# A change to a kernel

A Trainium2 kernel in raw Bass. Each change is traced through the code before it is run; then its result is given, and at the end why.

## The inputs

The reference program's inputs, by name, type and shape:

~~~text
x: float32 [4, 1024, 1024]
ctx_2048: float32 [4, 1024, 1024]
g_xattn: float32 [1]
g_ffn: float32 [1]
L0_xattn_Wq: float32 [1024, 1024]
L0_xattn_bq: float32 [1024]
L0_xattn_Wk: float32 [1024, 1024]
L0_xattn_bk: float32 [1024]
L0_xattn_Wv: float32 [1024, 1024]
L0_xattn_bv: float32 [1024]
L0_xattn_Wo: float32 [1024, 1024]
L0_xattn_bo: float32 [1024]
L0_ffn_w_gate: float32 [1024, 64]
L0_ffn_w_shared_up: float32 [1024, 512]
L0_ffn_w_shared_down: float32 [256, 1024]
L0_ffn_w_up: float32 [64, 1024, 256]
L0_ffn_w_down: float32 [64, 128, 1024]
~~~

## The kernel

This version passes the check below. Parts that the changes do not touch are left out, as marked.

~~~python
from contextlib import ExitStack
import concourse.bass as bass
from concourse import mybir
F32 = mybir.dt.float32
F16 = mybir.dt.float16
BF16 = mybir.dt.bfloat16
I32 = mybir.dt.int32
U32 = mybir.dt.uint32
ALU = mybir.AluOpType
ACT = mybir.ActivationFunctionType
AX_X = mybir.AxisListType.X
P = 128
N = 4096
D = 1024
H = 16
HD = D // H
KC = D // P
EPS = 1e-5
SCALE = 64.0
NEG = -1e30
BLK = 256
NBLK = N // BLK
TOK = P // H
QUAD = 4
PEELED = 3
NQ = BLK // (TOK * QUAD)
NT = N // P
E = 64
TOPK = 6
CAP = 512
TPE = CAP // P
HR = 128
HS = 256
class Step:
    def __init__(self, base, register=None, factor=0):
        self.base, self.register, self.factor = base, register, factor
    def plus(self, n):
        return Step(self.base + n, self.register, self.factor)
    def half(self):
        return Step(self.base // 2, self.register, self.factor // 2)
    def times(self, per, extra=0):
        n = self.base * per + extra
        return max(n, 0) if self.register is None else self.register * (self.factor * per) + n
# ... lines 44 to 49 stand in the diff
    for q, s in enumerate(SLOT):
        for stage, lag in (("weighted", 4), ("turned", 3), ("values", 1), ("scores", 0)):
# ... lines 52 to 58 stand in the diff
            return ctx.enter_context(nc.sbuf_tensor(name, shape, dt))
        def ps(name, shape, dt=F32):
# ... lines 61 to 68 stand in the diff
        xt_hi = sb("xt_hi", [P, KC, BLK], F16)
        xt_lo = sb("xt_lo", [P, KC, BLK], F16)
        ct_hi = sb("ct_hi", [P, KC, BLK], F16)
        ct_lo = sb("ct_lo", [P, KC, BLK], F16)
        qkv = sb("qkv", [P, 2, 3, P, H], F32)
        probs = sb("probs", [P, 2, QUAD, P], F32)
        probs_t = sb("probs_t", [P, 2, QUAD, P], F32)
        values = sb("values", [P, 2, QUAD, HD], F32)
# ... lines 77 to 80 left out
        rstd = sb("rstd", [P, 2], F32)
        power = sb("power", [P, 1], F32)
# ... lines 83 to 90 stand in the diff
        probs_ps = ps("probs_ps", [P, QUAD, P])
# ... lines 92 to 97 stand in the diff
        consts_made = sem("consts_made")
        x_landed = sem("x_landed")
# ... lines 100 to 105 left out
        x_turned = sem("x_turned")
        xt_hi_made = sem("xt_hi_made")
        xt_lo_made = sem("xt_lo_made")
        ct_hi_made = sem("ct_hi_made")
        ct_made = sem("ct_made")
        projected = sem("projected")
# ... lines 112 to 117 stand in the diff
        probs_made = sem("probs_made")
        probs_turned = sem("probs_turned")
        probs_kept = sem("probs_kept")
        values_turned = sem("values_turned")
        values_kept = sem("values_kept")
        attn_made = sem("attn_made")
# ... lines 124 to 129 stand in the diff
            for b in range(1, PEELED):
                step(Step(b), True, True, True)
            with eng.Fori(0, (NBLK - 1 - PEELED) // 2) as j:
                for r in range(2):
                    step(Step(PEELED + r, j, 2), True, True, True)
            step(Step(NBLK - 1), True, True, False)
            step(Step(NBLK), False, True, False)
        with nc.Block() as block:
            @block.sync
            def _(sp):
                sp.dma_start(bias[:], b_qkv).then_inc(bias_landed, 16)
                def load_x(b):
                    sp.wait_ge(x_turned, b.times(2))
                    sp.sem_inc(apart, 1)
                    sp.dma_start(x_in[:], x[bass.ds(b.times(BLK), BLK), :].rearrange("(a p) d -> p a d", p=P)
                                 ).then_inc(x_landed, 16)
                def load_ctx(b):
                    sp.wait_ge(ct_made, b.times(1))
                    sp.sem_inc(apart, 1)
                    sp.dma_start(c_in[:], ctx_t[:, bass.ds(b.times(BLK), BLK)].rearrange("(k p) t -> p k t", p=P)
                                 ).then_inc(c_landed, 16)
                def store(b):
                    sp.wait_ge(attn_kept, b.times(NQ, NQ))
                    sp.sem_inc(apart, 1)
                    par = b.base % 2
                    sp.dma_start(attn_dram[bass.ds(b.times(P), P), :],
# ... lines 156 to 170 stand in the diff
                for par in range(2):
                    sp.wait_ge(attn_stored[par], 16 * NBLK // 2)
# ... lines 173 to 190 stand in the diff
                    pool.tensor_scalar(veps[:, t:t + 1], moments[:, t, 1:2], EPS, None, ALU.add).then_inc(veps_made, 1)
                    pool.wait_ge(veps_made, b.times(2, t + 1))
                    pool.sem_inc(apart, 1)
                    pool.wait_ge(x_normed, b.times(2, t - 1))
                    pool.tensor_tensor(rstd[:, t:t + 1], veps[:, t:t + 1], power[:], ALU.pow).then_inc(rstd_made, 1)
                def split_ctx(b):
                    pool.wait_ge(ct_hi_made, b.times(1, 1))
                    pool.tensor_tensor(ct_lo[:], c_in[:], ct_hi[:], ALU.subtract).then_inc(ct_made, 1)
# ... lines 199 to 204 left out
                def first():
# ... lines 206 to 217 left out
                steps(pool, first, step)
            @block.scalar
            def _(act):
                def split_ctx(b):
# ... lines 222 to 227 stand in the diff
                    act.activation(xt_hi[:, :, t * P:(t + 1) * P], turn_ps[:], ACT.Copy).then_inc(xt_hi_made, 1)
                def keep(b, n):
                    par, part, head = b.base % 2, n // KC, 2 * (n % KC)
                    act.wait_ge(projected, b.times(CHUNKS, n + 1))
                    if n == 0:
                        act.wait_ge(attn_made, b.times(NQ, -NQ))
                    for half in range(2):
                        last = act.activation(qkv[half * HD:(half + 1) * HD, par, part, :, head],
                                              proj_ps[n % 2][0:HD, half * P:(half + 1) * P], ACT.Identity,
                                              bias=bias[0:HD, n:n + 1], scale=1.0 / SCALE)
                    last.then_inc(even_kept, 1)
                def exps(a, q):
                    act.wait_ge(max_made, a.times(NQ, q + 1))
# ... lines 241 to 247 stand in the diff
                def keep_probs(a, q):
                    act.wait_ge(probs_turned, a.times(NQ, q + 1))
# ... lines 250 to 259 stand in the diff
                def step(b, proj, attend, more):
# ... lines 261 to 268 stand in the diff
                                    exps(b.plus(-1), q)
                                if stage == "turned":
                                    keep_probs(b.plus(-1), q)
                        if more and n in TURN:
                            turn(b.plus(1), TURN.index(n))
                steps(act, first, step)
            @block.vector
            def _(dve):
                def moment(b, t):
                    dve.wait_ge(x_landed, b.times(16, 16))
                    for half in range(2):
                        last = dve.bn_stats(stats[:, t, half, :], x_in[:, t, half * 512:(half + 1) * 512])
# ... lines 281 to 289 left out
                def turn(b, t):
                    dve.wait_ge(xt_hi_made, b.times(2, t + 1))
                    dve.tensor_tensor(xt_lo[:, :, t * P:(t + 1) * P], turn_ps[:], xt_hi[:, :, t * P:(t + 1) * P],
                                      ALU.subtract).then_inc(xt_lo_made, 1)
                def keep(b, n):
                    par, part, head = b.base % 2, n // KC, 2 * (n % KC) + 1
                    dve.wait_ge(projected, b.times(CHUNKS, n + 1))
                    if n == 0:
                        dve.wait_ge(attn_made, b.times(NQ, -NQ))
                    for half in range(2):
                        last = dve.tensor_scalar(qkv[half * HD:(half + 1) * HD, par, part, :, head],
# ... lines 301 to 310 stand in the diff
                    dve.wait_ge(probs_made, a.times(NQ, q - 1))
                    dve.reciprocal(rsums[:, q % 2, :], sums[:, q % 2, :]).then_inc(rsum_made, 1)
                def keep_values(a, q):
                    dve.wait_ge(values_turned, a.times(NQ, q + 1))
                    dve.wait_ge(attn_made, a.times(NQ, q - 1))
                    dve.tensor_copy(values[:, q % 2], values_ps).then_inc(values_kept, 1)
                def keep_attn(a, q):
# ... lines 318 to 322 left out
                    for r in range(2):
                        last = dve.tensor_copy(attn[r * HD:(r + 1) * HD, par, half, :, t0:t0 + TOK * QUAD],
                                               got[:, r])
                    last.then_inc(attn_kept, 1)
                def first():
                    for t in range(2):
# ... lines 329 to 346 stand in the diff
                                    inverses(b.plus(-1), q)
# ... lines 348 to 362 left out
            def _(pe):
                def turn(b, t):
                    pe.wait_ge(x_normed, b.times(2, t + 1))
                    pe.wait_ge(xt_lo_made, b.times(2, t))
                    if b.base >= 2:
                        ahead = sum(s + 1 <= TURN[t] for s in SLOT)
                        pe.wait_ge(values_kept, b.plus(-2).times(NQ, ahead))
                    for k in range(KC):
                        last = pe.transpose(turn_ps[:, k, :], x_in[:, t, k * P:(k + 1) * P], ident[:])
                    last.then_inc(x_turned, 1)
                def project(b, n):
                    part, o = n // KC, n % KC
                    if n == 0:
# ... lines 376 to 387 stand in the diff
                    last.then_inc(projected, 1)
                def rows(q):
                    half = q % 2
                    return slice(half * HD, (half + 1) * HD)
                def group(a, part, q, g):
                    t0 = ((q // 2) * QUAD + g) * TOK
                    return qkv[rows(q), a.base % 2, part, t0:t0 + TOK, :].rearrange("d t h -> d (t h)")
                def scores(a, q):
# ... lines 396 to 408 stand in the diff
                    ahead = a.plus(2).times(2, sum(SLOT[q] + 1 > n for n in TURN))
                    pe.wait_ge(xt_lo_made, min(ahead, 2 * NBLK) if isinstance(ahead, int) else ahead)
                    pe.sem_inc(apart, 1)
                    for g in range(QUAD):
                        last = pe.transpose(values_ps[:, g, :], group(a, 2, q, g), ident[rows(q), rows(q)])
                    last.then_inc(values_turned, 1)
                def turn_probs(a, q):
                    pe.wait_ge(probs_made, a.times(NQ, q + 1))
                    pe.wait_ge(probs_kept, a.times(NQ, q))
                    for g in range(QUAD):
                        last = pe.transpose(probs_ps[:, g, :], probs[:, q % 2, g, :], ident[:])
                    last.then_inc(probs_turned, 1)
                def weigh(a, q):
                    pe.wait_ge(probs_kept, a.times(NQ, q + 1))
                    pe.wait_ge(values_kept, a.times(NQ, q + 1))
                    pe.wait_ge(attn_kept, a.times(NQ, q))
                    for g in range(QUAD):
                        last = pe.matmul(attn_ps[:, g, :], values[:, q % 2, g, :], probs_t[:, q % 2, g, :],
                                         start=True, stop=True)
                    last.then_inc(attn_made, 1)
                def first():
                    pe.wait_ge(consts_made, 5)
                    for t in range(2):
                        turn(Step(0), t)
                    pe.wait_ge(w_lo_made, CHUNKS)
                def step(b, proj, attend, more):
                    for n in range(CHUNKS):
                        if proj:
                            project(b, n)
                        if attend:
                            for stage, q in work_after(n):
                                {"scores": scores, "values": turn_values, "turned": turn_probs,
                                 "weighted": weigh}[stage](b.plus(-1), q)
# ... lines 442 to 448 stand in the diff
    with ExitStack() as ctx:
        def sb(name, shape, dt):
            return ctx.enter_context(nc.sbuf_tensor(name, shape, dt))
        def ps(name, shape, dt=F32):
            return ctx.enter_context(nc.psum_tensor(name, shape, dt))
        def sem(name):
# ... lines 455 to 461 stand in the diff
        stage_w = sb("stage_w", [P, 4, D], F32)
        bo_row = sb("bo_row", [P, D], F32)
        x_in = sb("rx_in", [P, 2, D], F32)
        a_in = sb("a_in", [P, 2, KC, P], F32)
        at = pair("at", [P, 2, KC, P])
        y = sb("y", [P, 2, D], F32)
# ... lines 468 to 503 left out
        turn_ps = ps("rturn_ps", [P, KC, P])
        up_ps = ps("up_ps", [P, 2 * HS])
        down_ps = ps("down_ps", [P, D])
# ... lines 507 to 509 left out
        consts_made = sem("consts_made")
        w_landed = [sem(f"w_landed{i}") for i in range(4)]
        w_hi_made = sem("w_hi_made")
        w_lo_made = sem("w_lo_made")
# ... lines 514 to 550 left out
        route_step = sem("route_step")
# ... lines 552 to 559 stand in the diff
        def steps(eng, first, step):
            first()
# ... lines 562 to 570 left out
        with nc.Block() as block:
            @block.sync
            def _(sp):
                def load(t):
                    par = t.base % 2
                    sp.wait_ge(y_made, t.times(1, -1))
                    sp.sem_inc(apart, 1)
                    sp.dma_start(x_in[:, par], x[bass.ds(t.times(P), P), :]).then_inc(x_landed[par], 16)
                    sp.wait_ge(at_lo_made, t.times(1, -1))
                    sp.sem_inc(apart, 1)
                    half = par
                    sp.dma_start(a_in[:, par].rearrange("p k t -> p (k t)"),
# ... lines 583 to 590 stand in the diff
                    sp.wait_ge(empty_made, 2)
                    sp.dma_start(table_dram.rearrange("(p c) o -> p (c o)", p=P),
                                 empty[:].rearrange("p c o -> p (c o)")).then_inc(table_cleared, 16)
                    sp.wait_ge(zeros_made, 1)
                    for i, spare in enumerate((rows_dram, out)):
                        sp.dma_start(spare[N:N + CAP, :].rearrange("(p a) d -> p a d", p=P),
                                     zeros[:].unsqueeze(1).broadcast_to([P, TPE, D])).then_inc(spare_cleared[i], 16)
# ... lines 598 to 834 left out
            def _(pe):
                def three(to, stationary, moving, chunks, these=None):
                    for c in these or range(chunks):
                        pe.matmul(to, stationary(0, c), moving(0, c), start=(c == 0), stop=False)
                        pe.matmul(to, stationary(0, c), moving(1, c), start=False, stop=False)
                        last = pe.matmul(to, stationary(1, c), moving(0, c), start=False, stop=(c == chunks - 1))
                    return last
                def project(t, half, these=None):
                    cols = slice(half * 512, (half + 1) * 512)
                    return three(o_ps[:, cols], lambda i, c: at[i][:, t.base % 2, c, :],
# ... lines 845 to 851 stand in the diff
                        pe.wait_ge(y_made, t.times(1))
                        project(t, 0)
                    if down_it:
# ... lines 855 to 857 left out
                        for c in range(HC):
                            last = pe.transpose(ht_ps[:, c, :], hidden[:, c * P:(c + 1) * P], ident[:])
# ... lines 860 to 902 left out
def expert_phase(nc, persistent, w_up, w_down, rows_dram, table_dram, out):
    ident, apart = persistent["ident"], persistent["apart"]
    with ExitStack() as ctx:
        def sb(name, shape, dt):
            return ctx.enter_context(nc.sbuf_tensor(name, shape, dt))
        def ps(name, shape, dt=F32):
            return ctx.enter_context(nc.psum_tensor(name, shape, dt))
        def sem(name):
            return ctx.enter_context(nc.semaphore("e_" + name))
# ... lines 912 to 915 left out
        rows = sb("rows", [P, 2 * TPE, D], F32)
        WU = KC * 2 * HR
# ... lines 918 to 920 left out
        w_hi = sb("ew_hi", [P, 2, WU + D], F16)
        w_lo = sb("ew_lo", [P, 2, WU + D], F16)
        xt_hi = sb("ext_hi", [P, 2, KC, CAP], F16)
        xt_lo = sb("ext_lo", [P, 2, KC, CAP], F16)
        gsig = sb("egsig", [P, CAP], F32)
        gated = sb("egated", [P, CAP], F32)
        hidden = sb("ehidden", [P, CAP], F32)
        h_hi = sb("h_hi", [P, 2, CAP], F16)
        h_lo = sb("h_lo", [P, 2, CAP], F16)
        outs = sb("outs", [P, TPE, D], F32)
# ... lines 931 to 942 stand in the diff
        turned = sem("turned")
        xt_hi_made = sem("xt_hi_made")
        xt_lo_made = sem("xt_lo_made")
# ... lines 946 to 952 left out
        down_made = sem("down_made")
# ... lines 954 to 959 stand in the diff
            first()
            for e in range(4):
                step(Step(e), True, e >= 1)
            with eng.Fori(0, (E - 6) // 2) as j:
# ... lines 964 to 968 left out
        with nc.Block() as block:
            @block.sync
            def _(sp):
                def load_w(e):
                    par = e.base % 2
                    for part in (UP, DOWN):
                        sp.wait_ge(w_lo_made[part], e.times(1, -1))
                        sp.sem_inc(apart, 1)
                    sp.dma_start(w_in[:, par, 0:WU].rearrange("p (k n) -> p k n", k=KC),
                                 w_up[bass.ds(e.times(D), D), :].rearrange("(k p) n -> p k n", p=P)
                                 ).then_inc(w_landed[UP][par], 16)
                    sp.dma_start(w_in[:, par, WU:WU + D], w_down[bass.ds(e.times(HR), HR), :]
                                 ).then_inc(w_landed[DOWN][par], 16)
                def first():
# ... lines 983 to 988 stand in the diff
                        load_w(e.plus(2))
                steps(sp, first, step)
            @block.gpsimd
# ... lines 992 to 999 stand in the diff
                    pool.wait_ge(index_made, e.times(1, 1))
                    pool.sem_inc(apart, 1)
                    for k in range(TPE):
# ... lines 1003 to 1009 stand in the diff
                    pool.wait_ge(right_kept, e.times(TPE, -TPE))
                    pool.sem_inc(apart, 1)
                    pool.tensor_copy(weight[:, e.base % 2, :], table[:, bass.ds(e.times(TPE), TPE), 1]
                                     ).then_inc(weight_made, 1)
                def add(e):
                    for k in range(TPE):
                        pool.wait_ge(rows_added[k], e.times(16))
                        pool.sem_inc(apart, 1)
# ... lines 1018 to 1044 left out
            def _(act):
                def split_w(e, part):
                    w = (slice(None), e.base % 2, part_cols[part])
                    act.wait_ge(w_landed[part][e.base % 2], e.half().times(16, 16))
                    if part == UP:
                        act.wait_ge(v_made, e.times(1, -1))
                    else:
                        act.wait_ge(down_made, e.times(2 * TPE, -2 * TPE))
                    act.activation(w_hi[w], w_in[w], ACT.Copy, scale=SCALE).then_inc(w_hi_made[part], 1)
                def split_h(e):
                    act.wait_ge(hidden_made, e.times(1, 1))
                    act.wait_ge(down_made, e.times(2 * TPE, -2 * TPE))
                    act.activation(h_hi[:, e.base % 2, :], hidden[:], ACT.Copy).then_inc(h_hi_made, 1)
                def turn(e, k):
# ... lines 1059 to 1065 stand in the diff
                    for k in range(TPE):
                        turn(Step(0), k)
                def step(e, up, down):
                    par = e.base % 2
                    for k in range(TPE):
                        if up and more(e, 1):
# ... lines 1072 to 1074 left out
                        if up and k == 1:
                            act.wait_ge(g_made, e.times(1, 1))
                            act.wait_ge(gated_made, e.times(1))
                            act.activation(gsig[:], g_ps[:], ACT.Sigmoid, scale=1.0 / SCALE).then_inc(gsig_made, 1)
                        if up and k == 2:
                            split_w(e, DOWN)
                    if down:
                        s = e.plus(-1)
                        for k in range(TPE):
                            act.wait_ge(down_made, s.times(2 * TPE, 2 * k + 1))
# ... lines 1085 to 1091 stand in the diff
                                split_h(e)
                    elif up:
                        split_h(e)
                steps(act, first, step)
            @block.vector
            def _(dve):
                def split_w(e, part):
                    w = (slice(None), e.base % 2, part_cols[part])
                    dve.wait_ge(w_hi_made[part], e.times(1, 1))
                    dve.scalar_tensor_tensor(w_lo[w], w_in[w], SCALE, w_hi[w], ALU.mult, ALU.subtract
                                             ).then_inc(w_lo_made[part], 1)
# ... lines 1103 to 1109 stand in the diff
                    dve.wait_ge(gated_made, e.times(1, 1))
                    dve.wait_ge(h_lo_made, e.times(1))
                    dve.tensor_tensor(hidden[:], gated[:], v_ps[:], ALU.mult).then_inc(hidden_made, 1)
                def split_h(e):
                    dve.wait_ge(h_hi_made, e.times(1, 1))
                    dve.tensor_tensor(h_lo[:, e.base % 2, :], hidden[:], h_hi[:, e.base % 2, :], ALU.subtract
                                      ).then_inc(h_lo_made, 1)
                def first():
# ... lines 1118 to 1120 left out
                def step(e, up, down):
                    par = e.base % 2
                    for k in range(TPE):
# ... lines 1124 to 1127 left out
                        if up and k == 2:
                            dve.wait_ge(gsig_made, e.times(1, 1))
                            dve.scalar_tensor_tensor(gated[:], g_ps[:], 1.0 / SCALE ** 2, gsig[:],
                                                     ALU.mult, ALU.mult).then_inc(gated_made, 1)
# ... lines 1132 to 1134 left out
                    if down:
                        s = e.plus(-1)
                        for k in range(TPE):
                            dve.wait_ge(down_made, s.times(2 * TPE, 2 * k + 2))
# ... lines 1139 to 1145 stand in the diff
                                split_h(e)
                    elif up:
                        split_h(e)
                steps(dve, first, step)
            @block.tensor
# ... lines 1151 to 1161 stand in the diff
                    out = (g_ps, v_ps)[part][:]
                    for c in range(half * KC // 2, (half + 1) * KC // 2):
                        at = c * 2 * HR + part * HR
                        wh, wl = (w[:, par, at:at + HR] for w in (w_hi, w_lo))
                        pe.matmul(out, wh, xt_hi[:, par, c, :], start=(c == 0), stop=False)
                        pe.matmul(out, wh, xt_lo[:, par, c, :], start=False, stop=False)
                        last = pe.matmul(out, wl, xt_hi[:, par, c, :], start=False, stop=(c == KC - 1))
                    if half == 1:
                        last.then_inc((g_made, v_made)[part], 1)
                def down_tile(s, k):
                    par = s.base % 2
# ... lines 1173 to 1182 stand in the diff
                        turn(Step(0), k)
                def step(e, up, down):
                    if up:
                        pe.wait_ge(w_lo_made[UP], e.times(1, 1))
                        pe.wait_ge(xt_lo_made, e.times(TPE, TPE))
# ... lines 1188 to 1200 left out
def gated_cross_attention_and_moe(nc, x, ctx_t, w_qkv, b_qkv, w_o, b_o, gains, w_gate, w_shared_up,
                                  w_shared_down, w_up, w_down, out):
    attn_dram = nc.dram_tensor("attn_dram", [NBLK * P, KC * BLK], F32, kind="Internal").ap()
    rows_dram = nc.dram_tensor("rows_dram", [N + CAP, D], F32, kind="Internal").ap()
    table_dram = nc.dram_tensor("table_dram", [E * CAP, 2], F32, kind="Internal").ap()
    with ExitStack() as ctx:
        def sb(name, shape, dt):
            return ctx.enter_context(nc.sbuf_tensor(name, shape, dt))
        persistent = {
            "ident": sb("ident", [P, P], F32),
            "gates": sb("gates", [P, 4], F32),
        }
        ident, gates = persistent["ident"], persistent["gates"]
        persistent["apart"] = apart = ctx.enter_context(nc.semaphore("apart"))
# ... lines 1215 to 1217 left out
        with nc.Block() as block:
            @block.sync
            def _(sp):
                sp.dma_start(gates[:, 2:4], gains.to_broadcast([P, 2])).then_inc(gains_landed, 16)
            @block.scalar
            def _(act):
# ... lines 1224 to 1226 left out
                act.activation(gates[:, 2:4], gates[:, 0:2], ACT.Copy, scale=1.0 / SCALE).then_inc(tanh_made, 1)
            @block.gpsimd
            def _(pool):
                pool.memset(ident[:], 0.0).then_inc(cleared, 1)
# ... lines 1231 to 1239 stand in the diff
    import concourse.bacc as bacc
    from concourse.bass_utils import run_bass_kernel_spmd
# ... lines 1242 to 1266 left out
~~~

## The check

Each version is built for the chip and then run in the instruction-level simulator with its race detector on. The run must end, and the outputs must be finite and agree with the reference within bounds. A version can fail by a data race, a semaphore race, a deadlock, NaN or inf, wrong values, a read of memory that it has not written, or a refusal by the build. The simulator fills memory that was never written with NaN and refuses most reads of bytes that still belong to an earlier tile.

## Change 1, to the kernel above

~~~diff
--- before.py
+++ after.py
@@ -44,6 +44,7 @@
 CHUNKS = 3 * KC
 SLOT = [0, 2, 5, 8, 10, 13, 16, 18]
 TURN = [12, 18]
+WO_SPLIT = 10
 STATS = [3, 4]
 def work_after(n):
     found = []
@@ -52,7 +53,7 @@
             if s + lag == n:
                 found.append((stage, q))
     return sorted(found, key=lambda f: f[1])
-def attention_phase(nc, persistent, x, ctx_t, w_qkv, b_qkv, attn_dram):
+def attention_phase(nc, persistent, wq_wo, x, ctx_t, w_qkv, b_qkv, w_o, attn_dram):
     ident, apart = persistent["ident"], persistent["apart"]
     with ExitStack() as ctx:
         def sb(name, shape, dt):
@@ -61,8 +62,10 @@
             return ctx.enter_context(nc.psum_tensor(name, shape, dt))
         def sem(name):
             return ctx.enter_context(nc.semaphore(name))
-        w_hi = sb("w_hi", [P, 3, KC, D], F16)
-        w_lo = sb("w_lo", [P, 3, KC, D], F16)
+        wk_wv = [sb(f"wk_wv_{part}", [P, 2, KC, D], F16) for part in ("hi", "lo")]
+        def weights(i):
+            return [wq_wo[i][:], wk_wv[i][:, 0], wk_wv[i][:, 1]]
+        w_hi, w_lo = weights(0), weights(1)
         bias = sb("bias", [P, 3 * KC], F32)
         x_in = sb("x_in", [P, 2, D], F32)
         c_in = sb("c_in", [P, KC, BLK], F32)
@@ -83,8 +86,8 @@
         neg_max = sb("neg_max", [P, 2, QUAD], F32)
         sums = sb("sums", [P, 2, QUAD], F32)
         rsums = sb("rsums", [P, 2, QUAD], F32)
-        own = sb("own", [TOK, P], BF16)
-        others = sb("others", [TOK, QUAD * P], BF16)
+        masked = sb("masked", [P, 2, QUAD, P], F32)
+        mask = sb("mask", [P, P], F32)
         turn_ps = ps("turn_ps", [P, KC, P])
         proj_ps = [ps(f"proj_ps{i}", [P, 512]) for i in range(2)]
         score_ps = [ps(f"score_ps{i}", [P, QUAD, P]) for i in range(2)]
@@ -92,6 +95,9 @@
         attn_ps = ps("attn_ps", [HD, QUAD, P])
         values_ps = turn_ps[:, 0:2, :].rearrange("p k (c d) -> p (k c) d", d=HD)
         w_landed = [sem(f"w_landed{i}") for i in range(4)]
+        wo_landed = [sem(f"wo_landed{i}") for i in range(4)]
+        wo_hi_made = sem("wo_hi_made")
+        wo_lo_made = sem("wo_lo_made")
         w_hi_made = sem("w_hi_made")
         w_lo_made = sem("w_lo_made")
         bias_landed = sem("bias_landed")
@@ -112,6 +118,7 @@
         even_kept = sem("even_kept")
         odd_kept = sem("odd_kept")
         scored = sem("scored")
+        masked_made = sem("masked_made")
         max_made = sem("max_made")
         exp_made = sem("exp_made")
         rsum_made = sem("rsum_made")
@@ -124,6 +131,8 @@
         attn_kept = sem("attn_kept")
         attn_stored = [sem(f"attn_stored{i}") for i in range(2)]
         stage_w = attn[:, :, :, :, :].rearrange("p a b k t -> p (a b) (k t)")
+        stage_wo = [x_in[:, i] for i in range(2)] + [
+            c_in[:, i * 4:(i + 1) * 4, :].rearrange("p k t -> p (k t)") for i in range(2)]
         def steps(eng, first, step):
             first()
             step(Step(0), True, False, True)
@@ -156,15 +165,23 @@
                                  attn[:, par].rearrange("p a k t -> p (a k t)")).then_inc(attn_stored[par], 16)
                 def first():
                     load_x(Step(0))
-                    load_ctx(Step(0))
                     for m in range(CHUNKS):
                         sp.wait_ge(w_lo_made, max(m - 3, 0))
-                        sp.sem_inc(apart, 1)
                         sp.dma_start(stage_w[:, m % 4, :], w_qkv[m * P:(m + 1) * P, :]).then_inc(w_landed[m % 4], 16)
+                        if m == KC - 1:
+                            load_ctx(Step(0))
+                def load_wo():
+                    sp.wait_ge(x_turned, 2 * NBLK)
+                    sp.wait_ge(ct_made, NBLK)
+                    for m in range(KC):
+                        sp.wait_ge(wo_lo_made, max(m - 3, 0))
+                        sp.dma_start(stage_wo[m % 4], w_o[m * P:(m + 1) * P, :]).then_inc(wo_landed[m % 4], 16)
                 def step(b, proj, attend, more):
                     if more:
                         load_x(b.plus(1))
                         load_ctx(b.plus(1))
+                    elif proj:
+                        load_wo()
                     if attend:
                         store(b.plus(-1))
                 steps(sp, first, step)
@@ -173,18 +190,14 @@
             @block.gpsimd
             def _(pool):
                 pool.memset(power[:], -0.5).then_inc(consts_made, 1)
-                pool.memset(own[:], 0.0).then_inc(consts_made, 1)
-                pool.memset(others[:], NEG).then_inc(consts_made, 1)
+                pool.memset(mask[:], 0.0).then_inc(consts_made, 1)
+                pool.wait_ge(consts_made, 2)
+                by_token = mask[:].rearrange("p (t h) -> p t h", h=H)
+                pool.affine_select(out=by_token, in_=by_token, compare_op=ALU.is_ge, fill=NEG, base=0,
+                                   pattern=[[-H, TOK], [0, H]], channel_multiplier=1).then_inc(consts_made, 1)
                 pool.wait_ge(consts_made, 3)
-                pool.affine_select(out=own[:].rearrange("k (t h) -> k t h", h=H),
-                                   in_=own[:].rearrange("k (t h) -> k t h", h=H),
-                                   compare_op=ALU.not_equal, fill=1.0, base=0,
-                                   pattern=[[-1, TOK], [0, H]], channel_multiplier=1).then_inc(consts_made, 1)
-                pool.affine_select(out=others[:].rearrange("k (g t h) -> k g t h", g=QUAD, h=H),
-                                   in_=others[:].rearrange("k (g t h) -> k g t h", g=QUAD, h=H),
-                                   compare_op=ALU.not_equal, fill=0.0, base=0,
-                                   pattern=[[0, QUAD], [-1, TOK], [0, H]],
-                                   channel_multiplier=1).then_inc(consts_made, 1)
+                pool.affine_select(out=by_token, in_=by_token, compare_op=ALU.is_ge, fill=NEG, base=H - 1,
+                                   pattern=[[H, TOK], [0, H]], channel_multiplier=-1).then_inc(consts_made, 1)
                 def deviation(b, t):
                     pool.wait_ge(moments_made, b.times(2, t + 1))
                     pool.sem_inc(apart, 1)
@@ -222,6 +235,14 @@
                     act.wait_ge(c_landed, b.times(16, 16))
                     act.wait_ge(projected, b.times(CHUNKS))
                     act.activation(ct_hi[:], c_in[:], ACT.Copy).then_inc(ct_hi_made, 1)
+                def split_w(m):
+                    act.wait_ge(w_landed[m % 4], 16 * (m // 4 + 1))
+                    act.activation(w_hi[m // KC][:, m % KC, :], stage_w[:, m % 4, :], ACT.Copy, scale=SCALE
+                                   ).then_inc(w_hi_made, 1)
+                def split_wo(m):
+                    act.wait_ge(projected, (NBLK - 1) * CHUNKS + KC)
+                    act.wait_ge(wo_landed[m % 4], 16 * (m // 4 + 1))
+                    act.activation(wq_wo[0][:, m, :], stage_wo[m % 4], ACT.Copy, scale=SCALE).then_inc(wo_hi_made, 1)
                 def turn(b, t):
                     act.wait_ge(x_turned, b.times(2, t + 1))
                     act.wait_ge(projected, b.times(CHUNKS, KC - CHUNKS))
@@ -241,7 +262,7 @@
                     act.wait_ge(probs_turned, a.times(NQ, q - 1))
                     act.wait_ge(rsum_made, a.times(NQ, q - 1))
                     for g in range(QUAD):
-                        last = act.activation(probs[:, q % 2, g, :], score_ps[q % 2][:, g, :], ACT.Exp,
+                        last = act.activation(probs[:, q % 2, g, :], masked[:, q % 2, g, :], ACT.Exp,
                                               bias=neg_max[:, q % 2, g:g + 1],
                                               accum_out=sums[:, q % 2, g:g + 1])
                     last.then_inc(exp_made, 1)
@@ -250,10 +271,8 @@
                     act.wait_ge(attn_made, a.times(NQ, q - 1))
                     act.activation(probs_t[:, q % 2], probs_ps[:], ACT.Copy).then_inc(probs_kept, 1)
                 def first():
-                    for m in range(CHUNKS):
-                        act.wait_ge(w_landed[m % 4], 16 * (m // 4 + 1))
-                        act.activation(w_hi[:, m // KC, m % KC, :], stage_w[:, m % 4, :], ACT.Copy, scale=SCALE
-                                       ).then_inc(w_hi_made, 1)
+                    for m in range(KC):
+                        split_w(m)
                     for t in range(2):
                         turn(Step(0), t)
                     act.wait_ge(bias_landed, 16)
@@ -261,8 +280,13 @@
                     if proj:
                         split_ctx(b)
                     for n in range(CHUNKS):
+                        if proj and not attend and n < KC:
+                            for m in (KC + 2 * n, KC + 2 * n + 1):
+                                split_w(m)
                         if proj:
                             keep(b, n)
+                        if proj and not more and 0 <= n - WO_SPLIT < KC:
+                            split_wo(n - WO_SPLIT)
                         if attend:
                             for stage, q in work_after(n):
                                 if stage == "scores":
@@ -301,10 +325,23 @@
                                                  proj_ps[n % 2][HD:P, half * P:(half + 1) * P],
                                                  1.0 / SCALE, bias[HD:P, n:n + 1], ALU.mult, ALU.add)
                     last.then_inc(odd_kept, 1)
+                def split_w(m):
+                    dve.wait_ge(w_hi_made, m + 1)
+                    dve.scalar_tensor_tensor(w_lo[m // KC][:, m % KC, :], stage_w[:, m % 4, :], SCALE,
+                                             w_hi[m // KC][:, m % KC, :], ALU.mult, ALU.subtract
+                                             ).then_inc(w_lo_made, 1)
+                def split_wo(m):
+                    dve.wait_ge(wo_hi_made, m + 1)
+                    dve.scalar_tensor_tensor(wq_wo[1][:, m, :], stage_wo[m % 4], SCALE, wq_wo[0][:, m, :],
+                                             ALU.mult, ALU.subtract).then_inc(wo_lo_made, 1)
                 def maxima(a, q):
                     dve.wait_ge(scored, a.times(NQ, q + 1))
                     dve.wait_ge(exp_made, a.times(NQ, q - 1))
-                    dve.tensor_reduce(neg_max[:, q % 2, :], score_ps[q % 2][:], AX_X, ALU.max, negate=True
+                    dve.tensor_tensor(masked[:, q % 2], score_ps[q % 2][:],
+                                      mask[:].unsqueeze(1).broadcast_to([P, QUAD, P]), ALU.add
+                                      ).then_inc(masked_made, 1)
+                    dve.wait_ge(masked_made, a.times(NQ, q + 1))
+                    dve.tensor_reduce(neg_max[:, q % 2, :], masked[:, q % 2], AX_X, ALU.max, negate=True
                                       ).then_inc(max_made, 1)
                 def inverses(a, q):
                     dve.wait_ge(exp_made, a.times(NQ, q + 1))
@@ -329,18 +366,21 @@
                         moment(Step(0), t)
                     for t in range(2):
                         norm(Step(0), t)
-                    for m in range(CHUNKS):
-                        dve.wait_ge(w_hi_made, m + 1)
-                        dve.scalar_tensor_tensor(w_lo[:, m // KC, m % KC, :], stage_w[:, m % 4, :], SCALE,
-                                                 w_hi[:, m // KC, m % KC, :], ALU.mult, ALU.subtract
-                                                 ).then_inc(w_lo_made, 1)
+                    for m in range(KC):
+                        split_w(m)
                     for t in range(2):
                         turn(Step(0), t)
                     dve.wait_ge(bias_landed, 16)
+                    dve.wait_ge(consts_made, 4)
                 def step(b, proj, attend, more):
                     for n in range(CHUNKS):
+                        if proj and not attend and n < KC:
+                            for m in (KC + 2 * n, KC + 2 * n + 1):
+                                split_w(m)
                         if proj:
                             keep(b, n)
+                        if proj and not more and 0 <= n - WO_SPLIT < KC:
+                            split_wo(n - WO_SPLIT)
                         if attend:
                             for stage, q in work_after(n - 1):
                                 if stage == "scores":
@@ -376,12 +416,14 @@
                         pe.wait_ge(xt_lo_made, b.times(2, 2))
                     if n == KC:
                         pe.wait_ge(ct_made, b.times(1, 1))
+                    if o == 0 and b.register is None and b.base == 0:
+                        pe.wait_ge(w_lo_made, n + KC)
                     pe.wait_ge(even_kept, b.times(CHUNKS, n - 1))
                     pe.wait_ge(odd_kept, b.times(CHUNKS, n - 1))
                     hi, lo = (xt_hi, xt_lo) if part == 0 else (ct_hi, ct_lo)
                     out = proj_ps[n % 2][:, 0:BLK]
                     for k in range(KC):
-                        wh, wl = (w[:, part, k, o * P:(o + 1) * P] for w in (w_hi, w_lo))
+                        wh, wl = (w[part][:, k, o * P:(o + 1) * P] for w in (w_hi, w_lo))
                         pe.matmul(out, wh, hi[:, k, :], start=(k == 0), stop=False)
                         pe.matmul(out, wh, lo[:, k, :], start=False, stop=False)
                         last = pe.matmul(out, wl, hi[:, k, :], start=False, stop=(k == KC - 1))
@@ -396,13 +438,10 @@
                     if q == 0:
                         pe.wait_ge(even_kept, a.times(CHUNKS, CHUNKS))
                         pe.wait_ge(odd_kept, a.times(CHUNKS, CHUNKS))
-                    pe.wait_ge(exp_made, a.times(NQ, q - 1))
-                    out = score_ps[q % 2]
-                    pe.matmul(out[:].rearrange("p g c -> p (g c)"), own[:], others[:], start=True, stop=False,
-                              skip_group_check=True)
+                    pe.wait_ge(masked_made, a.times(NQ, q - 1))
                     for g in range(QUAD):
-                        last = pe.matmul(out[:, g, :], group(a, 0, q, g), group(a, 1, q, g), start=False, stop=True,
-                                         skip_group_check=True)
+                        last = pe.matmul(score_ps[q % 2][:, g, :], group(a, 0, q, g), group(a, 1, q, g),
+                                         start=True, stop=True)
                     last.then_inc(scored, 1)
                 def turn_values(a, q):
                     pe.wait_ge(values_kept, a.times(NQ, q))
@@ -442,7 +481,7 @@
                         if more and n in TURN:
                             turn(b.plus(1), TURN.index(n))
                 steps(pe, first, step)
-def routing_phase(nc, persistent, x, w_o, b_o, w_gate, w_shared_up, w_shared_down, attn_dram, rows_dram,
+def routing_phase(nc, persistent, wo, x, b_o, w_gate, w_shared_up, w_shared_down, attn_dram, rows_dram,
                   table_dram, out):
     ident, gates, apart = persistent["ident"], persistent["gates"], persistent["apart"]
     HC = HS // P
@@ -455,7 +494,6 @@
             return ctx.enter_context(nc.semaphore("r_" + name))
         def pair(name, shape):
             return sb(name + "_hi", shape, F16), sb(name + "_lo", shape, F16)
-        wo = pair("wo", [P, KC, D])
         wg = pair("wg", [P, KC, E])
         up = pair("up", [P, KC, 2 * HS])
         down = pair("down", [P, HC, D])
@@ -552,8 +590,7 @@
         entry_made = sem("entry_made")
         scattered = [sem(f"scattered{i}") for i in range(2)]
         tokens_made = sem("tokens_made")
-        jobs = [(w_o[k * P:(k + 1) * P, :], D, wo[0][:, k, :], wo[1][:, k, :]) for k in range(KC)]
-        jobs += [(w_gate[k * P:(k + 1) * P, :], E, wg[0][:, k, :], wg[1][:, k, :]) for k in range(KC)]
+        jobs = [(w_gate[k * P:(k + 1) * P, :], E, wg[0][:, k, :], wg[1][:, k, :]) for k in range(KC)]
         jobs += [(w_shared_up[k * P:(k + 1) * P, :], 2 * HS, up[0][:, k, :], up[1][:, k, :]) for k in range(KC)]
         jobs += [(w_shared_down[k * P:(k + 1) * P, :], D, down[0][:, k, :], down[1][:, k, :]) for k in range(HC)]
         CHAIN = 14
@@ -583,8 +620,8 @@
                                  attn_dram[bass.ds(t.plus(-half).times(P // 2), P), half * D:(half + 1) * D]
                                  ).then_inc(a_landed[par], 16)
                 def first():
+                    load(Step(0))
                     sp.dma_start(bo_row[:], b_o.to_broadcast([P, D])).then_inc(row_landed, 16)
-                    load(Step(0))
                     for m, (source, width, _, _) in enumerate(jobs):
                         sp.wait_ge(w_lo_made, max(m - 3, 0))
                         sp.dma_start(stage_w[:, m % 4, 0:width], source).then_inc(w_landed[m % 4], 16)
@@ -845,7 +882,6 @@
                                  lambda i, c: wo[i][:, c, cols], KC, these)
                 def first():
                     pe.wait_ge(consts_made, 6)
-                    pe.wait_ge(w_lo_made, KC)
                 def step(t, project_it, up_it, down_it):
                     if project_it:
                         pe.wait_ge(at_lo_made, t.times(1, 1))
@@ -931,12 +967,13 @@
         turn_ps = ps("eturn_ps", [P, KC, P])
         g_ps = ps("g_ps", [P, CAP])
         v_ps = ps("v_ps", [P, CAP])
-        down_ps = [[ps(f"edown_ps{i}{j}", [P, 512]) for j in range(2)] for i in range(2)]
+        down_ps = [ps(f"edown_ps{i}", [P, D]) for i in range(2)]
+        spare_turn_ps = down_ps[1][:].rearrange("p (k t) -> p k t", k=KC)
         table_landed = sem("table_landed")
         index_made = sem("index_made")
         target_made = sem("target_made")
         weight_made = sem("weight_made")
-        gathered = [sem(f"gathered{i}") for i in range(2)]
+        gathered = [[sem(f"gathered{i}_{k}") for k in range(TPE)] for i in range(2)]
         w_landed = [[sem(f"w_landed{part}{i}") for i in range(2)] for part in (UP, DOWN)]
         w_hi_made = [sem(f"w_hi_made{part}") for part in (UP, DOWN)]
         w_lo_made = [sem(f"w_lo_made{part}") for part in (UP, DOWN)]
@@ -954,6 +991,8 @@
         left_kept = sem("left_kept")
         right_kept = sem("right_kept")
         rows_added = [sem(f"rows_added{k}") for k in range(TPE)]
+        def turned_ps(e, k):
+            return spare_turn_ps if e.register is None and e.base == 0 and k % 2 else turn_ps[:]
         def more(e, ahead):
             return not (isinstance(e.times(1), int) and e.base + ahead >= E)
         def steps(eng, first, step):
@@ -983,6 +1022,8 @@
                     sp.dma_start(table[:].rearrange("p c o -> p (c o)"),
                                  table_dram.rearrange("(p c) o -> p (c o)", p=P)).then_inc(table_landed, 16)
                     load_w(Step(0))
+                    for k in range(TPE):
+                        sp.wait_ge(gathered[0][k], 16)
                     load_w(Step(1))
                 def step(e, up, down):
                     if more(e, 2):
@@ -992,8 +1033,9 @@
             def _(pool):
                 def gather(e):
                     par = e.base % 2
-                    pool.wait_ge(gathered[par], e.half().times(16 * TPE))
-                    pool.sem_inc(apart, 1)
+                    for k in range(TPE):
+                        pool.wait_ge(gathered[par][k], e.half().times(16))
+                        pool.sem_inc(apart, 1)
                     pool.wait_ge(turned, e.times(TPE, -TPE))
                     pool.sem_inc(apart, 1)
                     pool.tensor_copy(index[:, par, :], table[:, bass.ds(e.times(TPE), TPE), 0]).then_inc(index_made, 1)
@@ -1003,7 +1045,7 @@
                         pool.indirect_dma_start(
                             out=rows[:, par * TPE + k, :], out_offset=None, in_=rows_dram,
                             in_offset=bass.IndirectOffsetOnAxis(ap=index[:, par, k:k + 1], axis=0),
-                            bounds_check=N + CAP - 1, oob_is_err=True).then_inc(gathered[par], 16)
+                            bounds_check=N + CAP - 1, oob_is_err=True).then_inc(gathered[par][k], 16)
                 def weights(e):
                     pool.wait_ge(left_kept, e.times(TPE, -TPE))
                     pool.sem_inc(apart, 1)
@@ -1059,7 +1101,7 @@
                     act.wait_ge(turned, e.times(TPE, k + 1))
                     if k == 0:
                         act.wait_ge(v_made, e.times(1, -1))
-                    act.activation(xt_hi[:, e.base % 2, :, k * P:(k + 1) * P], turn_ps[:], ACT.Copy
+                    act.activation(xt_hi[:, e.base % 2, :, k * P:(k + 1) * P], turned_ps(e, k), ACT.Copy
                                    ).then_inc(xt_hi_made, 1)
                 def first():
                     split_w(Step(0), UP)
@@ -1085,7 +1127,7 @@
                             if k == 0:
                                 act.wait_ge(weight_made, s.times(1, 1))
                             act.wait_ge(rows_added[k], s.times(16))
-                            act.activation(outs[:, k, 0:512], down_ps[k % 2][0][:], ACT.Copy,
+                            act.activation(outs[:, k, 0:512], down_ps[k % 2][:, 0:512], ACT.Copy,
                                            scale=weight[:, s.base % 2, k:k + 1]
                                            ).then_inc(left_kept, 1)
                             if up and k == 0:
@@ -1103,7 +1145,7 @@
                 def turn(e, k):
                     dve.wait_ge(xt_hi_made, e.times(TPE, k + 1))
                     cols = slice(k * P, (k + 1) * P)
-                    dve.tensor_tensor(xt_lo[:, e.base % 2, :, cols], turn_ps[:], xt_hi[:, e.base % 2, :, cols],
+                    dve.tensor_tensor(xt_lo[:, e.base % 2, :, cols], turned_ps(e, k), xt_hi[:, e.base % 2, :, cols],
                                       ALU.subtract).then_inc(xt_lo_made, 1)
                 def multiply(e):
                     dve.wait_ge(v_made, e.times(1, 1))
@@ -1139,7 +1181,7 @@
                             if k == 0:
                                 dve.wait_ge(weight_made, s.times(1, 1))
                             dve.wait_ge(rows_added[k], s.times(16))
-                            dve.tensor_scalar(outs[:, k, 512:D], down_ps[k % 2][1][:],
+                            dve.tensor_scalar(outs[:, k, 512:D], down_ps[k % 2][:, 512:D],
                                               weight[:, s.base % 2, k:k + 1], None, ALU.mult
                                               ).then_inc(right_kept, 1)
                             if up and k == 1:
@@ -1151,11 +1193,11 @@
             def _(pe):
                 def turn(e, k):
                     par = e.base % 2
-                    if k == 0:
-                        pe.wait_ge(gathered[par], e.half().times(16 * TPE, 16 * TPE))
-                    pe.wait_ge(xt_lo_made, e.times(TPE, k))
+                    pe.wait_ge(gathered[par][k], e.half().times(16, 16))
+                    first = e.register is None and e.base == 0
+                    pe.wait_ge(xt_lo_made, max(k - 1, 0) if first else e.times(TPE, k))
                     for c in range(KC):
-                        last = pe.transpose(turn_ps[:, c, :], rows[:, par * TPE + k, c * P:(c + 1) * P], ident[:])
+                        last = pe.transpose(turned_ps(e, k)[:, c, :], rows[:, par * TPE + k, c * P:(c + 1) * P], ident[:])
                     last.then_inc(turned, 1)
                 def up_half(e, part, half):
                     par = e.base % 2
@@ -1173,10 +1215,11 @@
                     for half, kept in ((0, left_kept), (1, right_kept)):
                         pe.wait_ge(kept, s.times(TPE, k - 1))
                         cols = slice(WU + half * 512, WU + (half + 1) * 512)
+                        to = down_ps[k % 2][:, half * 512:(half + 1) * 512]
                         hh, hl = (h[:, par, k * P:(k + 1) * P] for h in (h_hi, h_lo))
-                        pe.matmul(down_ps[k % 2][half][:], hh, w_hi[:, par, cols], start=True, stop=False)
-                        pe.matmul(down_ps[k % 2][half][:], hh, w_lo[:, par, cols], start=False, stop=False)
-                        pe.matmul(down_ps[k % 2][half][:], hl, w_hi[:, par, cols], start=False, stop=True
+                        pe.matmul(to, hh, w_hi[:, par, cols], start=True, stop=False)
+                        pe.matmul(to, hh, w_lo[:, par, cols], start=False, stop=False)
+                        pe.matmul(to, hl, w_hi[:, par, cols], start=False, stop=True
                                   ).then_inc(down_made, 1)
                 def first():
                     for k in range(TPE):
@@ -1231,9 +1274,12 @@
                 pool.wait_ge(cleared, 1)
                 pool.affine_select(out=ident[:], in_=ident[:], compare_op=ALU.not_equal, fill=1.0, base=0,
                                    pattern=[[-1, P]], channel_multiplier=1)
-        attention_phase(nc, persistent, x, ctx_t, w_qkv, b_qkv, attn_dram)
-        routing_phase(nc, persistent, x, w_o, b_o, w_gate, w_shared_up, w_shared_down, attn_dram, rows_dram,
-                      table_dram, out)
+        with ExitStack() as until_routed:
+            wq_wo = [until_routed.enter_context(nc.sbuf_tensor(f"wq_wo_{part}", [P, KC, D], F16))
+                     for part in ("hi", "lo")]
+            attention_phase(nc, persistent, wq_wo, x, ctx_t, w_qkv, b_qkv, w_o, attn_dram)
+            routing_phase(nc, persistent, wq_wo, x, b_o, w_gate, w_shared_up, w_shared_down, attn_dram, rows_dram,
+                          table_dram, out)
         expert_phase(nc, persistent, w_up, w_down, rows_dram, table_dram, out)
 def kernel(**inputs):
     import numpy as np
~~~

### Trace

1. The hunks in order.
- Constants and arguments: `WO_SPLIT = 10` is new, and `wq_wo` and `w_o` are passed in.
- Attention weights: `w_hi` and `w_lo` become lists over `wq_wo` and two new `wk_wv` tensors.
- Scores: `own` and `others` give way to `masked` (4096 bytes) and `mask` (512 bytes).
- Semaphores: `wo_landed`, `wo_hi_made`, `wo_lo_made` and `masked_made` are added.
- `stage_wo` aliases `x_in` and `c_in`.
- SP: the first context load moves behind weight load 7, and `load_wo` is new.
- Pool: the constants are rebuilt as one mask.
- ACT and DVE: `first` splits 8 weight chunks instead of 24, the other 16 move into step 0, and `split_wo` is new.
- PE: `project` gains a wait on `w_lo_made`, and `scores` loses the mask matmul.
- Routing: `wo` is passed in and its load jobs go. PE's `pe.wait_ge(w_lo_made, KC)` goes.
- Expert: `down_ps` becomes two 2-bank tensors, `spare_turn_ps` aliases one, and `gathered` is split per k.
- Outer function: `until_routed` holds `wq_wo`.

2. SBUF in attention, bytes per partition.
- ident and gates: 528. Weights: 32768 + 65536. bias: 96.
- x_in and c_in: 16384. The four xt/ct tensors: 16384. qkv: 49152.
- probs and probs_t: 8192. values: 2048. attn, sized by its staging view: 16384.
- The three softmax statistics: 96. masked and mask: 4608.
- The sum is 212176. The statistics tensors, partly left out, appear to be near 132 bytes, giving 212308.
- The Trainium skill gives 224 KiB minus 16 KiB of scratch, 212992 bytes. The printed sizes fit by a few hundred bytes, with little room for rounding of small tensors.

3. PSUM. Attention still uses 2 + 2 + 2 + 1 + 1 = 8 banks. Expert uses 2 + 1 + 1 + 4 = 8. Each down matmul writes 512 fp32 columns inside one bank.

4. Does the new mask hold the right values? `affine_select` number one keeps p - 16t >= 0 and fills NEG elsewhere. Number two keeps 15 + 16t - p >= 0. What remains zero is 16t <= p <= 16t + 15, the diagonal blocks. The waits at 2 and 3 order the memset and both selects.

5. How far does `consts_made` rise now? Pool's increments are power (1), the mask memset (2), the first select (3) and the second (4). Before, they were power, own, others and two selects, five in all. Every waiter on the attention semaphore therefore has to be checked. DVE gains `dve.wait_ge(consts_made, 4)`, which agrees with the new total.

6. PE's attention `first()` is printed and lies between the hunk that ends at old line 408 and the one that starts at 442. The offset is +39 on both sides, so nothing between them changed. It reads:
`pe.wait_ge(consts_made, 5)`
Four increments are printed against a wait for five. Might an omitted pool line supply a fifth? The old five printed increments matched the old wait exactly, and the omitted lines are untouched by the change. A sixth old increment would have made the old wait loose. On the printed lines PE stops here before its first transpose.

7. The same function ends with another unchanged line:
`pe.wait_ge(w_lo_made, CHUNKS)`
CHUNKS is 24. This is tested independently of step 6, assuming PE passes the constant wait.
- DVE `first` now runs `for m in range(KC): split_w(m)`, so `w_lo_made` reaches 8. The x_turn pair then proceeds.
- In DVE step 0 at n = 0, `split_w(8)` and `split_w(9)` bring the count to 10. `keep(b, 0)` follows with `dve.wait_ge(projected, b.times(CHUNKS, n + 1))`, a wait for 1.
- `projected` is incremented only in PE's `project`, which comes after `first`. PE needs 24 and DVE stands at 10 needing `projected` at 1.
- ACT also reaches `keep(b, 0)` after `split_w(9)` and waits for the same value.
No engine can release another. The new wait inside `project`, n + 8 at n = 0, 8 and 16, would be met stage by stage, but the old one in front of it is not. This cycle closes entirely on printed lines, with no dependence on omitted pool code.

8. Could something fail before that stop? SP loads chunks 0 to 7, each reuse of a staging slot waiting for `w_lo_made` at m - 3. Chunk 7 waits for 4, and `load_ctx(Step(0))` then waits for 0. ACT waits for `w_landed` before each read, and DVE waits for `w_hi_made`. The reads before the stop are all behind producers.

9. Would the score path be sound if reached? `maxima` reads `score_ps` (PSUM) and `mask` (SBUF), one PSUM input, which VectorE allows. It waits `exp_made` at q - 1 before rewriting `masked[:, q % 2]`, and waits `masked_made` before the reduction. PE waits `masked_made` at q - 1 before reusing the score bank. ACT reads `masked` after `max_made`. Dropping the old `exp_made` wait is therefore covered, since ACT no longer reads the score bank.

10. The `w_o` load, if reached: `sp.wait_ge(x_turned, 2 * NBLK)` is 32, all transposes out of `x_in`. `sp.wait_ge(ct_made, NBLK)` is 16, all reads of `c_in`. ACT's overwrite of the query weights waits for `projected` at 15 * 24 + 8 = 368, the end of the last block's query part. DVE follows `wo_hi_made`. The m = 4 load waits `wo_lo_made` at 1. The order holds.

11. Expert, if reached: for expert 0, turns 0 and 2 use `turn_ps`, and 1 and 3 the spare. Turn k waits `xt_lo_made` at k - 1, so turn 2 waits for 1, after turn 0's last reader. Down matmuls into the spare banks come in step 1, and expert 0's up work in step 0 already waits `xt_lo_made` at 4. The separate `gathered[par][k]` semaphores remove sharing between in-flight DMAs, and the pool waits for the previous count before issuing again.

12. Weighing. The mask, score and staging changes close on printed waits. The SBUF total is near its limit but fits as added, so a refusal is the lesser possibility. The missing fifth increment in step 6 is met first, and the PE/DVE cycle in step 7 stops every schedule even without it. The forecast is that PE never gets past attention's `first()` and the kernel hangs.

Verdict before the run: it deadlocks (chance of passing: 2 in 100).

### Result

The version deadlocked.

~~~text
DeadlockException: Deadlock detected!
simulate(): machine quiescent with 8 timeline(s) still parked — deadlock:
  The program has branches, so an instruction said to be still to come may never run.
  Core 0: PE is stuck at I-3267 (EventSemaphore, just before kernel.py:411): consts_made (Sem117) is 4 and must be >= 5. Everything found on this core that adds to it has run; PL I-272 (TensorScalarAffineSelect, kernel.py:199) is the last in program order.
  Core 0: SP is stuck at I-115 (DMACopy, kernel.py:170): w_lo_made (Sem115) is 8 and must be >= 9. DVE I-1827 (TensorScalarPtr, kernel.py:330) would add 1, but comes 3 instructions after I-1821, where DVE is stuck; 15 more instructions would add to it.
  Core 0: DVE is stuck at I-1821 (TensorTensor, kernel.py:316): xt_hi_made (Sem126) is 0 and must be >= 1. ACT I-596 (Activation, kernel.py:249) would add 1, but comes 1 instruction after I-595, where ACT is stuck; 11 more instructions would add to it.
  Core 0: ACT is stuck at I-595 (EventSemaphore, just before kernel.py:249): x_turned (Sem125) is 0 and must be >= 1. PE I-3275 (Matmult, kernel.py:411) would add 1, but comes 8 instructions after I-3267, where PE is stuck; 11 more instructions would add to it.
  Core 0: PL is stuck at I-290 (TensorTensor, kernel.py:211): ct_hi_made (Sem128) is 0 and must be >= 1. ACT I-603 (Activation, kernel.py:237) would add 1, but comes 5 instructions after I-595, where ACT is stuck; 5 more instructions would add to it.
~~~

## Trying a fix

Step 6 found this fault: PE stands at consts_made 4 against a wait for 5, after PL's last increment. The wait must name four. Step 7's cycle lies behind it: w_lo_made against CHUNKS before any project, so that wait goes; project's own n + KC waits cover each weight part.

~~~diff
--- before.py
+++ after.py
@@ -467,8 +467,7 @@
                     last.then_inc(attn_made, 1)
                 def first():
-                    pe.wait_ge(consts_made, 5)
+                    pe.wait_ge(consts_made, 4)
                     for t in range(2):
                         turn(Step(0), t)
-                    pe.wait_ge(w_lo_made, CHUNKS)
                 def step(b, proj, attend, more):
                     for n in range(CHUNKS):
~~~

PE passes at the fourth constant and transposes, and DVE reaches w_lo_made 8, which releases the first projection. The waits for 16 and 24 are met by the splits at n = 3 and n = 7 of step 0, which need only earlier projections. No space changes. The remaining risk is in left-out routing waits on w_lo_made, since the job list shrank to 18, and in the later phases that have not yet run. Chance of passing: 86 in 100.

The patched version deadlocked.

~~~text
DeadlockException: Deadlock detected!
simulate(): machine quiescent with 54 timeline(s) still parked — deadlock:
  core 0 I-131: parked on SemWait { wait: SyncWait { sync_type: semaphore, id: 115, ant_name: Some("w_lo_made"), wait_mode: sem_ge_imm, wait_value: Some(17), wait_reg: None }, receive_overhead_ns: 0 }
  core 0 I-1856: parked on SemWait { wait: SyncWait { sync_type: semaphore, id: 118, ant_name: Some("x_landed"), wait_mode: sem_ge_imm, wait_value: Some(32), wait_reg: None }, receive_overhead_ns: 7 }
  core 0 I-1857: parked on DeviceAcquire { device: Engine { engine: DVE, component: WAIT_STAGE }, role: OTHER, parts: DeviceParts { mask: 65535, mode: 0 } }
  core 0 I-1860: parked on DeviceAcquire { device: Engine { engine: DVE, component: WAIT_STAGE }, role: OTHER, parts: DeviceParts { mask: 65535, mode: 0 } }
[cut]
~~~

### A second try, on top of the first

The first fault is gone: both PE waits in first() no longer appear, and a cycle they hid now shows. The message is cut. Its w_lo_made wait for 17 is SP's before weight load m = 20, since m - 3 = 17. Its x_landed wait for 32 is DVE's moment of block 1. STATS = [3, 4] makes n = 3 of step 0 the likely place, as the call is left out. DVE has then made 8 + 2 * 4 = 16 chunks. SP issues load_x for block 1 only after load 23, which needs w_lo_made 20. The change's pace of two splits per n set this off. A repair must reach 20 before that moment. Four splits per n on ACT and DVE reach 24 at n = 3, and leave the load order and STATS alone.

~~~diff
--- before.py
+++ after.py
@@ -281,6 +281,6 @@
                         split_ctx(b)
                     for n in range(CHUNKS):
-                        if proj and not attend and n < KC:
-                            for m in (KC + 2 * n, KC + 2 * n + 1):
+                        if proj and not attend and n < KC // 2:
+                            for m in range(KC + 4 * n, KC + 4 * n + 4):
                                 split_w(m)
                         if proj:
@@ -375,6 +375,6 @@
                 def step(b, proj, attend, more):
                     for n in range(CHUNKS):
-                        if proj and not attend and n < KC:
-                            for m in (KC + 2 * n, KC + 2 * n + 1):
+                        if proj and not attend and n < KC // 2:
+                            for m in range(KC + 4 * n, KC + 4 * n + 4):
                                 split_w(m)
                         if proj:
~~~

Chunks 8 to 23 are split once each by n = 3, in the same order on ACT and DVE. SP can then finish load 23, and load_x for block 1 needs only x_turned 2, already made in first(). PE's waits for 16 and 24 are met sooner. Space and staging order stay as they were. Left-out routing waits and later phases remain unproven by a run, which is the main risk. Chance of passing: 80 in 100.

The patched version passed the check.

The pass confirms that the pace of four breaks the second cycle, on the simulator and not on a chip. It cures the fault and gives up part of the interleaving: the 16 splits are spread over the first four values of `n` instead of the first eight. The place of DVE's moment was guessed at from `STATS`.

"The wait must name four" is false: PE reads no constant that it counts, so `pe.wait_ge(consts_made, 4)` is spare order. "A repair must reach 20" is false: `load_x(Step(1))` could stand earlier. The splits at n = 3 and n = 7 do not "need only earlier projections": SP must load their chunks. Removing the `CHUNKS` wait was not run alone.

## Why change 1 failed

A wait passes only if enough increments can run before it without the waiter having passed it. The rule comes from the code and the messages. Before the change five increments met PE's wait, and all 24 splits ran in `first()`, so both waits in PE's `first()` could be met. The Trainium skill's hang page lists unsatisfiable semaphore waits as a usual cause, so a chip would hang too.

The first try's run showed a further cycle with the same rule, one queue further on: a load that an engine awaits stands in SP's program behind loads that need more splits than that engine makes before its wait. Before the change DVE finished the splits in `first()`, ahead of any wait for block 1 of `x`.

The other fault, `pe.wait_ge(w_lo_made, CHUNKS)`, follows from the code and was removed before a run could reach it. Nothing is lost by removing it, since `project` in block 0 waits for `n + KC` splits at each part.

The trace in hindsight. The forecast was right, and step 6 decided it. Step 6 left open whether an omitted Pool line adds a fifth increment; the message settles that none does. One remark in step 7 is false, that the waits inside `project` would be met stage by stage: it did not check SP's load of block 1 of `x`, and the first try's run stopped with SP still waiting for the seventeenth split. Step 7's own cycle is sound by the code but was never reached.

Step 2 rested on a guess about the left-out statistics tensors; since the program was built and simulated, the space does fit. Steps 9 to 11 concern code after the stop, and the patched version ran that code and passed.

To carry over. When a change drops or moves instructions that increment a semaphore, recount how far it can rise before each wait and check every remaining absolute wait on it, including waits in engine prologues that the diff does not touch. Then follow each queue of loads that waits on the moved work: a load behind it may be one that the working engine needs first.
